# A change to a kernel

A Trainium2 kernel in raw Bass. Each change is traced through the code before it is run; then its result is given, and at the end why.

## The inputs

The reference program's inputs, by name, type and shape:

~~~text
dense_ctx: float32 [1024, 16]
ids: int32 [1024, 32]
tbl_0: float32 [1000, 16]
tbl_1: float32 [1000, 16]
tbl_2: float32 [1000, 16]
tbl_3: float32 [1250, 16]
tbl_4: float32 [12500, 16]
tbl_5: float32 [125000, 16]
tbl_6: float32 [125000, 16]
tbl_7: float32 [1250, 16]
tbl_8: float32 [1000, 16]
tbl_9: float32 [1250, 16]
tbl_10: float32 [1250, 16]
tbl_11: float32 [125000, 16]
tbl_12: float32 [1000, 16]
tbl_13: float32 [1000, 16]
tbl_14: float32 [12500, 16]
tbl_15: float32 [125000, 16]
tbl_16: float32 [12500, 16]
tbl_17: float32 [125000, 16]
tbl_18: float32 [125000, 16]
tbl_19: float32 [12500, 16]
tbl_20: float32 [1250, 16]
tbl_21: float32 [1000, 16]
tbl_22: float32 [125000, 16]
tbl_23: float32 [1000, 16]
tbl_24: float32 [1000, 16]
tbl_25: float32 [12500, 16]
tbl_26: float32 [1250, 16]
tbl_27: float32 [1000, 16]
tbl_28: float32 [12500, 16]
tbl_29: float32 [1000, 16]
tbl_30: float32 [1000, 16]
tbl_31: float32 [1000, 16]
W_top1: float32 [208, 512]
b_top1: float32 [512]
W_top2: float32 [512, 256]
b_top2: float32 [256]
W_top3: float32 [256, 1]
L0_rec_W0: float32 [32, 32, 64]
L0_rec_W1: float32 [32, 64, 64]
L0_rec_W2: float32 [32, 64, 64]
~~~

## The kernel

This version passes the check below.

~~~python
import concourse.bass as bass
from concourse import mybir
from contextlib import ExitStack
B, M, D, K = 1024, 32, 16, 64
P = 128
CHUNKS = B // P
COLS = D * P
HALF = COLS // 2
BLK = HALF // 2
TILES = M * K // P
STEPS = TILES // 2
DMA_STEPS = (0, 2, 4, 6)
EARLY_STEPS = tuple(s for s in DMA_STEPS if s < 6)
LATE_STEPS = tuple(s for s in DMA_STEPS if s >= 6)
PE_STEPS = tuple(s for s in range(STEPS) if s not in DMA_STEPS)
SHIFTS = 4
L1_TILES = M // 2 // SHIFTS + 1
L1_LAST = M // 2
SLOTS = 4
H1, H2 = 512, 256
QUART = COLS // 4
SOON, NEXT = 14, 8
SPREADS = 4 * len(PE_STEPS)
def spread_times():
    times = []
    for j in range(SPREADS):
        s = PE_STEPS[j // 4]
        at = max([2 * s + 3] + [t + 1 for t in times[-1:]])
        assert at <= 16 + 2 * s - 2
        times.append(at)
    return times
TIMES = spread_times()
HEAD = sum(t < TILES for t in TIMES)
def head(q):
    return {TIMES[j]: [("spread", q, j)] for j in range(HEAD)}
def tail(q):
    return {TIMES[j] - TILES: [("spread", q, j)] for j in range(HEAD, SPREADS)}
def spread_at(j):
    return 2 * PE_STEPS[j // 4] + j % 4 // 2, j % 2
def with_next(at, extra):
    at = {k: list(v) for k, v in at.items()}
    for pos, job in extra:
        at.setdefault(pos, []).append(job)
    return at
AFTER = max([TIMES[j] - TILES for j in range(HEAD, SPREADS)], default=-1) + 1
PLAN = [tail(0),
        with_next(head(1), [(5, ("parts", 0)), (6, ("parts", 1)), (7, ("x0", 0)), (8, ("x0", 1))]),
        with_next(tail(1), [(AFTER, ("parts", 2)), (AFTER + 1, ("parts", 3)),
                            (AFTER + 2, ("x0", 2)), (AFTER + 3, ("x0", 3))]),
        head(0)]
PLAN_LAST = [tail(0), head(1), tail(1), {}]
def in_order(plan):
    return [job for at in plan for k in sorted(at) for job in at[k]]
JOBS = in_order(PLAN)
JOBS_LAST = in_order(PLAN_LAST)
JOBS_FIRST = [("parts", i) for i in range(4)] + [("x0", i) for i in range(4)] + \
             [("spread", 0, j) for j in range(HEAD)]
assert len(JOBS) % 2 == 0
def build(nc, ids, tables, dense_t, ident, select, w0a, w0b, w1, w2, wt1, bt1, wt2, bt2, wt3, out):
    fp32, bf16, i32 = mybir.dt.float32, mybir.dt.bfloat16, mybir.dt.int32
    ALU = mybir.AluOpType
    ACT = mybir.ActivationFunctionType
    with ExitStack() as ctx:
        def sb(name, shape, dt=fp32):
            return ctx.enter_context(nc.sbuf_tensor(name, shape, dt))
        def ps(name, shape):
            return ctx.enter_context(nc.psum_tensor(name, shape, fp32))
        def sem(name):
            return ctx.enter_context(nc.semaphore(name))
        scratch = nc.dram_tensor("x0_scratch", (CHUNKS, 2 * M, COLS), fp32, kind="Internal").ap()
        ids_all = sb("ids_all", [P, CHUNKS + 1, M], i32)
        idx = sb("idx", [P, M], i32)
        rows = sb("rows", [P, M * D])
        rest = sb("rest", [P, M * D])
        parts = sb("parts", [P, 3, M * D], bf16)
        x0rep = sb("x0rep", [P, COLS])
        x0parts = sb("x0parts", [3 * M, COLS], bf16)
        x0shift = sb("x0shift", [P, L1_TILES, HALF])
        spread = sb("spread", [P, TILES, HALF])
        prod = sb("prod", [P, SLOTS, 2, HALF])
        prod1 = sb("prod1", [P, L1_TILES, HALF])
        w_1 = sb("w_1", [P, L1_TILES, K])
        w_1b = sb("w_1b", [P, L1_TILES, K])
        w_2 = sb("w_2", [P, TILES, K])
        w_3 = sb("w_3", [P, TILES, K])
        identb = sb("identb", [P, P], bf16)
        sel = sb("sel", [3 * M, 2 * len(PE_STEPS) + 1, P], bf16)
        relu_out = [sb(f"relu_out{l}", [P, BLK]) for l in range(3)]
        half_sum = sb("half_sum", [P, 2 * P])
        pair_sum = sb("pair_sum", [P, 3, P])
        last_sum = sb("last_sum", [P, P])
        z = sb("z", [P, 3, B])
        b_1 = sb("b_1", [P, H1 // P])
        b_2 = sb("b_2", [P, H2 // P])
        w_top3 = sb("w_top3", [P, H2 // P])
        y = x0rep[0:1, 0:B]
        w_top1 = sb("w_top1", [P, 3, H1])
        w_topd = sb("w_topd", [D, H1])
        w_top2 = sb("w_top2", [P, H1 // P, H2])
        dense = sb("dense", [D, B])
        h_1 = [prod[:, 2 * i, :, :].rearrange("p a n -> p (a n)").rearrange("p (t n) -> p t n", n=BLK)
               for i in range(2)]
        h_2 = [prod[:, 2 * i + 1, 0, :].rearrange("p (t n) -> p t n", n=BLK) for i in range(2)]
        SEL = 2 * len(PE_STEPS)
        flat = prod[:, :, :, :].rearrange("p s a n -> p (s a n)")
        sel_f32 = flat[0:3 * M, 0:(SEL + 1) * P]
        identf = flat[:, (SEL + 1) * P:(SEL + 2) * P]
        acc = [ps(f"acc{i}", [P, BLK]) for i in range(2)]
        staged = [ps(f"staged{i}", [P, BLK]) for i in range(2)]
        x1 = ps("x1", [P, HALF])
        x2 = ps("x2", [P, HALF])
        ids_in = sem("ids_in")
        consts_in = sem("consts_in")
        w1_in = sem("w1_in")
        w23_in = sem("w23_in")
        small_in = sem("small_in")
        tower_in = sem("tower_in")
        ids_padded = sem("ids_padded")
        idx_set = sem("idx_set")
        gathered = sem("gathered")
        split = sem("split")
        cast_done = sem("cast_done")
        w1_zeroed = sem("w1_zeroed")
        w1_folded = sem("w1_folded")
        filled = sem("filled")
        emptied = sem("emptied")
        scratch_in = [sem(f"scratch_in{i}") for i in range(2)]
        shift_in = sem("shift_in")
        spread_in = {s: sem(f"spread_in{s}") for s in DMA_STEPS}
        prod1_ready = sem("prod1_ready")
        prod1_free = sem("prod1_free")
        prod_ready = sem("prod_ready")
        prod_free = sem("prod_free")
        x1_ready = sem("x1_ready")
        x2_ready = sem("x2_ready")
        relu_ready = [sem(f"relu_ready{l}") for l in range(3)]
        relu_free = [sem(f"relu_free{l}") for l in range(3)]
        summed = sem("summed")
        passed = sem("passed")
        h1_mm, h1_out, h2_mm, h2_out = sem("h1_mm"), sem("h1_out"), sem("h2_mm"), sem("h2_out")
        y_mm, y_out, stored = sem("y_mm"), sem("y_out"), sem("stored")
        def job_no(c, job, jobs=JOBS):
            return len(JOBS_FIRST) + len(JOBS) * c + jobs.index(job)
        def spread_done(c, q, s, jobs):
            j = 4 * PE_STEPS.index(s) + 3
            if q == 1 or j >= HEAD:
                return 2 + job_no(c, ("spread", q, j), jobs) + 1
            if isinstance(c, int) and c == 0:
                return 2 + JOBS_FIRST.index(("spread", 0, j)) + 1
            return 2 + job_no(c - 1, ("spread", 0, j)) + 1
        def x0parts_done(c, i):
            if isinstance(c, int) and c == 0:
                return 2 + JOBS_FIRST.index(("parts", i)) + 1
            return 2 + job_no(c - 1, ("parts", i)) + 1
        def products_made(stage, i):
            return (STEPS + 1) * stage + i + 1
        FIRST_SUMS, SUMS = 1, 9
        block = ctx.enter_context(nc.Block())
        @block.sync
        def _(sp):
            def held(semaphore, value):
                sp.wait_ge(semaphore, value)
                sp.sem_inc(passed, 1)
            sp.dma_start(ids_all[:, 0:CHUNKS, :], ids.rearrange("(c p) m -> p c m", p=P)).then_inc(ids_in, 16)
            sp.dma_start(identf, ident).then_inc(consts_in, 16)
            sp.dma_start(sel_f32.rearrange("p (t n) -> p t n", n=P),
                         select).then_inc(consts_in, 16)
            sp.dma_start(w_1[:, 0:4, :], w0a[:, 0:4, :]).then_inc(w1_in, 16)
            sp.dma_start(w_1[0:L1_LAST, 4, :], w0a[0:L1_LAST, 4, :]).then_inc(w1_in, 16)
            sp.wait_ge(w1_zeroed, 1)
            sp.dma_start(w_1b[M:P, 0, :], w0b[M:P, 0, :]).then_inc(w1_in, 16)
            sp.dma_start(w_1b[:, 1:4, :], w0b[:, 1:4, :]).then_inc(w1_in, 16)
            sp.dma_start(w_1b[0:L1_LAST, 4, :], w0b[0:L1_LAST, 4, :]).then_inc(w1_in, 16)
            for w_sb, w_dram in ((w_2, w1), (w_3, w2)):
                for a in range(2):
                    sp.dma_start(w_sb[K * a:K * a + K, :, :],
                                 w_dram.rearrange("(t a) h k -> a h t k", a=2)[a]).then_inc(w23_in, 16)
            sp.dma_start(b_1[:, :], bt1.rearrange("(t p) -> p t", p=P), allow_slow_non_contiguous=True).then_inc(small_in, 16)
            sp.dma_start(b_2[:, :], bt2.rearrange("(t p) -> p t", p=P), allow_slow_non_contiguous=True).then_inc(small_in, 16)
            sp.dma_start(w_top3[:, :], wt3.rearrange("(t p) o -> p (t o)", p=P), allow_slow_non_contiguous=True).then_inc(small_in, 16)
            def store_x0(c, q, done):
                held(emptied, done)
                sp.dma_start(scratch[c, :, q * HALF:(q + 1) * HALF],
                             x0rep[0:2 * M, q * HALF:(q + 1) * HALF]).then_inc(scratch_in[q], 16)
            def load_shifts(c, q, pair):
                held(scratch_in[q], 16 * (c + 1))
                if not (isinstance(pair, int) and pair == 0):
                    held(prod1_ready, L1_TILES * pair)
                for g in range(SHIFTS):
                    at = scratch[c, g, q * HALF:(q + 1) * HALF]
                    src = bass.AP(tensor=at.tensor, offset=at.offset,
                                  ap=[[COLS, M], [SHIFTS * COLS, 4], [1, HALF]])
                    sp.dma_start(x0shift[M * g:M * g + M, 0:4, :], src).then_inc(shift_in, 16)
                sp.dma_start(x0shift[0:L1_LAST, 4, :],
                             scratch[c, M // 2:M // 2 + L1_LAST, q * HALF:(q + 1) * HALF]).then_inc(shift_in, 16)
            def load_spread(c, q, steps, stage):
                held(scratch_in[q], 16 * (c + 1))
                for s in steps:
                    if stage is not None:
                        held(prod_ready, products_made(stage, s + (s == STEPS - 1)))
                    for a in range(2):
                        at = scratch[c, 4 * s + a, q * HALF:(q + 1) * HALF]
                        src = bass.AP(tensor=at.tensor, offset=at.offset,
                                      ap=[[0, K], [2 * COLS, 2], [1, HALF]])
                        sp.dma_start(spread[K * a:K * a + K, 2 * s:2 * s + 2, :], src).then_inc(spread_in[s], 16)
            def load_tower():
                for a in range(2):
                    sp.dma_start(w_top1[K * a:K * a + K, :, :],
                                 wt1[0:3 * K, :].rearrange("(l p) n -> p l n", p=K)).then_inc(tower_in, 16)
                sp.dma_start(w_topd[:, :], wt1[3 * K:3 * K + D, :]).then_inc(tower_in, 16)
                sp.dma_start(w_top2[:, :, :], wt2.rearrange("(t p) n -> p t n", p=P)).then_inc(tower_in, 16)
                sp.dma_start(dense[:, :], dense_t).then_inc(tower_in, 16)
            store_x0(0, 0, 2 + 6)
            load_shifts(0, 0, 0)
            load_spread(0, 0, DMA_STEPS, None)
            store_x0(0, 1, 2 + 8)
            load_shifts(0, 1, 1)
            load_tower()
            with sp.Fori(0, CHUNKS - 1) as c:
                load_spread(c, 1, EARLY_STEPS, 4 * c + 1)
                store_x0(c + 1, 0, 2 + job_no(c, ("x0", 1)) + 1)
                load_spread(c, 1, LATE_STEPS, 4 * c + 1)
                load_shifts(c + 1, 0, 2 * c + 2)
                store_x0(c + 1, 1, 2 + job_no(c, ("x0", 3)) + 1)
                load_shifts(c + 1, 1, 2 * c + 3)
                load_spread(c + 1, 0, DMA_STEPS, 4 * c + 3)
            load_spread(CHUNKS - 1, 1, DMA_STEPS, 4 * (CHUNKS - 1) + 1)
            sp.wait_ge(y_out, 2)
            sp.dma_start(out.rearrange("b o -> o b"), y[:, :]).then_inc(stored, 16)
            sp.wait_ge(stored, 16)
        @block.gpsimd
        def _(pool):
            def held(semaphore, value):
                pool.wait_ge(semaphore, value)
                pool.sem_inc(passed, 1)
            def set_idx(c):
                nc.gpsimd.tensor_copy(idx[:, :], ids_all[:, c, :]).then_inc(idx_set, 1)
            def gather(fields):
                for m in fields:
                    nc.gpsimd.indirect_dma_start(
                        rows[:, m * D:(m + 1) * D], None, tables[m],
                        bass.IndirectOffsetOnAxis(ap=idx[:, m:m + 1], axis=0)).then_inc(gathered, 16)
            def split_rows(c, parts_read=0, first=False):
                held(gathered, 16 * M * (c + 1))
                if not first:
                    held(filled, parts_read)
                nc.gpsimd.tensor_copy(parts[:, 0, :], rows[:, :]).then_inc(split, 1)
                pool.wait_ge(split, 4 * c + 1)
                nc.gpsimd.tensor_tensor(rest[:, :], rows[:, :], parts[:, 0, :], ALU.subtract).then_inc(split, 1)
                held(split, 4 * c + 2)
                nc.gpsimd.tensor_copy(parts[:, 1, :], rest[:, :]).then_inc(split, 1)
                pool.wait_ge(split, 4 * c + 3)
                nc.gpsimd.tensor_tensor(parts[:, 2, :], rest[:, :], parts[:, 1, :], ALU.subtract).then_inc(split, 1)
            def layer_1(c, q, x0_done):
                pair = 2 * c + q
                pool.wait_ge(emptied, x0_done)
                pool.wait_ge(shift_in, 16 * (SHIFTS + 1) * (pair + 1))
                for j in range(L1_TILES):
                    n = P if j < L1_TILES - 1 else L1_LAST
                    pool.wait_ge(prod1_free, L1_TILES * pair + j + 1)
                    nc.gpsimd.tensor_tensor(prod1[0:n, j, :], x0rep[0:n, q * HALF:(q + 1) * HALF],
                                            x0shift[0:n, j, :], ALU.mult).then_inc(prod1_ready, 1)
            def sum_d(c, q, layer, so_far):
                r = relu_out[layer]
                pair = 2 * c + q
                pool.wait_ge(summed, so_far)
                pool.wait_ge(relu_ready[layer], pair + (2 if layer == 2 else 1))
                nc.gpsimd.tensor_tensor(half_sum[:, :], r[:, 0:2 * P], r[:, 2 * P:4 * P],
                                        ALU.add).then_inc(relu_free[layer], 1)
                pool.wait_ge(relu_free[layer], pair + 2)
                to = pair_sum[:, layer, :] if q == 0 else last_sum[:, :]
                nc.gpsimd.tensor_tensor(to, half_sum[:, 0:P], half_sum[:, P:2 * P], ALU.add).then_inc(summed, 1)
                if q == 1:
                    held(summed, so_far + 1)
                    nc.gpsimd.tensor_tensor(z[:, layer, bass.ts(c, P)], pair_sum[:, layer, :],
                                            last_sum[:, :], ALU.add).then_inc(summed, 1)
            pool.sem_inc(relu_free[0], 1)
            pool.sem_inc(relu_free[1], 1)
            pool.sem_inc(relu_free[2], 1)
            nc.gpsimd.memset(ids_all[:, CHUNKS, :], 0).then_inc(ids_padded, 1)
            pool.wait_ge(ids_padded, 1)
            pool.wait_ge(ids_in, 16)
            set_idx(0)
            pool.wait_ge(idx_set, 1)
            gather(range(M))
            split_rows(0, first=True)
            set_idx(1)
            pool.wait_ge(idx_set, 2)
            pool.wait_ge(split, 4)
            gather(range(SOON + NEXT))
            layer_1(0, 1, 2 + 8)
            gather(range(SOON + NEXT, M))
            sum_d(0, 0, 0, 0)
            def chunk(c, last):
                sums = FIRST_SUMS + SUMS * c
                if not last:
                    split_rows(c + 1, parts_read=len(JOBS_FIRST) + len(JOBS) * c)
                    set_idx(c + 2)
                    held(idx_set, c + 3)
                    held(split, 4 * (c + 2))
                    gather(range(SOON))
                sum_d(c, 0, 1, sums)
                sum_d(c, 1, 0, sums + 1)
                if not last:
                    layer_1(c + 1, 0, 2 + job_no(c, ("x0", 1)) + 1)
                    gather(range(SOON, SOON + NEXT))
                sum_d(c, 0, 2, sums + 3)
                sum_d(c, 1, 1, sums + 4)
                if not last:
                    layer_1(c + 1, 1, 2 + job_no(c, ("x0", 3)) + 1)
                    sum_d(c + 1, 0, 0, sums + 6)
                    gather(range(SOON + NEXT, M))
                    sum_d(c, 1, 2, sums + 7)
                else:
                    sum_d(c, 1, 2, sums + 6)
            with pool.Fori(0, CHUNKS - 1) as c:
                chunk(c, False)
            chunk(CHUNKS - 1, True)
            pool.wait_ge(gathered, 16 * M * (CHUNKS + 1))
        @block.vector
        def _(dve):
            nc.vector.memset(w_1b[0:M, 0, :], 0.0).then_inc(w1_zeroed, 1)
            dve.wait_ge(consts_in, 32)
            nc.vector.tensor_copy(identb[:, :], identf).then_inc(cast_done, 1)
            nc.vector.tensor_copy(sel[:, :, :].rearrange("p t n -> p (t n)"), sel_f32).then_inc(cast_done, 1)
            dve.wait_ge(w1_in, 80)
            dve.wait_ge(w1_zeroed, 1)
            nc.vector.tensor_tensor(w_1[:, 0:4, :], w_1[:, 0:4, :], w_1b[:, 0:4, :], ALU.add).then_inc(w1_folded, 1)
            nc.vector.tensor_tensor(w_1[0:L1_LAST, 4, :], w_1[0:L1_LAST, 4, :], w_1b[0:L1_LAST, 4, :],
                                    ALU.add).then_inc(w1_folded, 1)
            dve.wait_ge(cast_done, 2)
            def products(n, s, x):
                dve.wait_ge(prod_free, n + 1)
                if s < STEPS - 1:
                    nc.vector.tensor_tensor(prod[:, s % SLOTS, :, :], spread[:, 2 * s:2 * s + 2, :],
                                            x[:, :].rearrange("p (a n) -> p a n", a=1).to_broadcast([P, 2, HALF]),
                                            ALU.mult).then_inc(prod_ready, 1)
                else:
                    for a in range(2):
                        nc.vector.tensor_tensor(prod[:, s % SLOTS, a, :], spread[:, 2 * s + a, :], x[:, :],
                                                ALU.mult).then_inc(prod_ready, 1)
            dve.wait_ge(emptied, 2 + 6)
            dve.wait_ge(shift_in, 16 * (SHIFTS + 1))
            for j in range(L1_TILES):
                n = P if j < L1_TILES - 1 else L1_LAST
                nc.vector.tensor_tensor(prod1[0:n, j, :], x0rep[0:n, 0:HALF], x0shift[0:n, j, :],
                                        ALU.mult).then_inc(prod1_ready, 1)
            def chunk(c, jobs):
                for q in range(2):
                    n = 4 * STEPS * c + 2 * STEPS * q
                    dve.wait_ge(x1_ready, 2 * c + q + 1)
                    for s in range(STEPS):
                        if s in DMA_STEPS:
                            dve.wait_ge(spread_in[s], 32 * (2 * c + q + 1))
                        else:
                            dve.wait_ge(emptied, spread_done(c, q, s, jobs))
                        products(n + s, s, x1)
                    dve.wait_ge(x2_ready, 2 * c + q + 1)
                    for s in range(STEPS):
                        products(n + STEPS + s, s, x2)
            with dve.Fori(0, CHUNKS - 1) as c:
                chunk(c, JOBS)
            chunk(CHUNKS - 1, JOBS_LAST)
        @block.scalar
        def _(act):
            act.sem_inc(emptied, 2)
            act.sem_inc(relu_ready[2], 1)
            def empty(n, bank, job):
                src = staged[bank % 2]
                act.wait_ge(filled, n + 1)
                if job[0] == "spread":
                    t, blk = spread_at(job[2])
                    nc.scalar.activation(spread[:, t, blk * BLK:(blk + 1) * BLK], src[:, :],
                                         ACT.Copy).then_inc(emptied, 1)
                elif job[0] == "x0":
                    i = job[1]
                    nc.scalar.activation(x0rep[:, i * QUART:(i + 1) * QUART], src[:, :],
                                         ACT.Copy).then_inc(emptied, 1)
                else:
                    i = job[1]
                    nc.scalar.activation(x0parts[:, i * QUART:(i + 1) * QUART],
                                         src[0:3 * M, 0:QUART // 2].bitcast(bf16), ACT.Copy).then_inc(emptied, 1)
            def twice(bank, to, ready, layer, pair):
                for blk in range(2):
                    for half in range(2):
                        last = nc.scalar.activation(to[K * half:K * half + K, blk * BLK:(blk + 1) * BLK],
                                                    acc[bank][K * blk:K * blk + K, :], ACT.Relu)
                last.then_inc(ready, 1)
                once(bank, layer, pair)
            def once(bank, layer, pair):
                act.wait_ge(relu_free[layer], pair + 1)
                nc.scalar.activation(relu_out[layer][:, :], acc[bank][:, :], ACT.Relu).then_inc(relu_ready[layer], 1)
            def contracted(c, stage):
                act.wait_ge(prod_free, SLOTS + 4 * STEPS * c + STEPS * (stage + 1))
            def contracted_1(pair):
                act.wait_ge(prod1_free, L1_TILES * (pair + 2))
            for n, job in enumerate(JOBS_FIRST):
                empty(n, n, job)
            contracted_1(0)
            twice(1, x1, x1_ready, 0, 0)
            def chunk(c, plan, last):
                base, k = len(JOBS_FIRST) + len(JOBS) * c, 0
                def stage_jobs(at):
                    nonlocal k
                    for pos in sorted(at):
                        for job in at[pos]:
                            if job in (("x0", 0), ("x0", 2)):
                                q = job[1] // 2
                                act.wait_ge(prod1_ready, L1_TILES * (2 * c + q + 1))
                                act.wait_ge(scratch_in[q], 16 * (c + 1))
                            empty(base + k, len(JOBS_FIRST) + k, job)
                            k += 1
                stage_jobs(plan[0])
                contracted(c, 0)
                twice(0, x2, x2_ready, 1, 2 * c)
                contracted_1(2 * c + 1)
                twice(1, x1, x1_ready, 0, 2 * c + 1)
                stage_jobs(plan[1])
                contracted(c, 1)
                once(0, 2, 2 * c)
                stage_jobs(plan[2])
                contracted(c, 2)
                twice(1, x2, x2_ready, 1, 2 * c + 1)
                if not last:
                    contracted_1(2 * c + 2)
                    twice(0, x1, x1_ready, 0, 2 * c + 2)
                stage_jobs(plan[3])
                contracted(c, 3)
                once(0 if last else 1, 2, 2 * c + 1)
            with act.Fori(0, CHUNKS - 1) as c:
                chunk(c, PLAN, False)
            chunk(CHUNKS - 1, PLAN_LAST, True)
            act.wait_ge(small_in, 48)
            for i in range(2):
                act.wait_ge(h1_mm, i + 1)
                for t in range(H1 // P):
                    last = nc.scalar.activation(h_1[i][:, t, :], (x1, x2)[t // 2][:, (t % 2) * BLK:(t % 2 + 1) * BLK],
                                                ACT.Relu, bias=b_1[:, t:t + 1])
                last.then_inc(h1_out, 1)
                act.wait_ge(h2_mm, i + 1)
                for t in range(H2 // P):
                    last = nc.scalar.activation(h_2[i][:, t, :], acc[t][:, :], ACT.Relu, bias=b_2[:, t:t + 1])
                last.then_inc(h2_out, 1)
                act.wait_ge(y_mm, i + 1)
                nc.scalar.activation(y[:, i * BLK:(i + 1) * BLK], staged[i][0:1, :], ACT.Copy).then_inc(y_out, 1)
        @block.tensor
        def _(pe):
            pe.sem_inc(prod1_free, L1_TILES)
            pe.sem_inc(prod_free, SLOTS)
            def job_matmuls(c, n, bank, job):
                to = staged[bank % 2]
                if job == ("parts", 0):
                    pe.wait_ge(split, 4 * (c + 1))
                if job[0] == "x0":
                    pe.wait_ge(emptied, x0parts_done(c, job[1]))
                pe.wait_ge(emptied, n + 1)
                if job[0] == "spread":
                    _, q, j = job
                    col = q * HALF + (j % 2) * BLK
                    nc.tensor.matmul(to[:, :], sel[:, j // 2, :], x0parts[:, col:col + BLK],
                                     start=True, stop=True).then_inc(filled, 1)
                elif job[0] == "x0":
                    nc.tensor.matmul(to[:, :], sel[:, SEL, :], x0parts[:, job[1] * QUART:(job[1] + 1) * QUART],
                                     start=True, stop=True).then_inc(filled, 1)
                else:
                    for i in range(4):
                        d = 4 * job[1] + i
                        src = parts[:, 0, d:d + 1]
                        three = bass.AP(tensor=src.tensor, offset=src.offset,
                                        ap=[list(src.ap[0]), [D, 3 * M]])
                        last = nc.tensor.transpose(to[0:3 * M, i * P // 2:(i + 1) * P // 2].bitcast(bf16), three,
                                                   identb[:, :])
                    last.then_inc(filled, 1)
            def contract(bank, w, moving, start, stop):
                for blk in range(2):
                    last = nc.tensor.matmul(acc[bank][K * blk:K * blk + K, :], w,
                                            moving[:, blk * BLK:(blk + 1) * BLK], start=start, stop=stop)
                return last
            def layer_1(c, q, bank):
                for j in range(L1_TILES):
                    n = P if j < L1_TILES - 1 else L1_LAST
                    pe.wait_ge(prod1_ready, L1_TILES * (2 * c + q) + j + 1)
                    contract(bank, w_1[0:n, j, :], prod1[0:n, j, :], j == 0,
                             j == L1_TILES - 1).then_inc(prod1_free, 1)
            def layer(c, stage, bank, w, at, base, k):
                for i in range(TILES):
                    if i % 2 == 0:
                        pe.wait_ge(prod_ready, products_made(stage, i // 2))
                    elif i == TILES - 1:
                        pe.wait_ge(prod_ready, products_made(stage, STEPS))
                    last = contract(bank, w[:, i, :], prod[:, i // 2 % SLOTS, i % 2, :], i == 0, i == TILES - 1)
                    if i % 2 == 1:
                        last.then_inc(prod_free, 1)
                    for job in at.get(i, ()):
                        job_matmuls(c + 1, base + k, len(JOBS_FIRST) + k, job)
                        k += 1
                return k
            pe.wait_ge(consts_in, 32)
            pe.wait_ge(cast_done, 2)
            for n, job in enumerate(JOBS_FIRST):
                job_matmuls(0, n, n, job)
            pe.wait_ge(w1_folded, 2)
            layer_1(0, 0, 1)
            pe.wait_ge(w23_in, 64)
            def chunk(c, plan, last):
                base = len(JOBS_FIRST) + len(JOBS) * c
                stage = 4 * c
                pe.wait_ge(relu_ready[0], 2 * c + 1)
                k = layer(c, stage, 0, w_2, plan[0], base, 0)
                pe.wait_ge(relu_ready[2], 2 * c + 1)
                layer_1(c, 1, 1)
                pe.wait_ge(relu_ready[1], 2 * c + 1)
                k = layer(c, stage + 1, 0, w_3, plan[1], base, k)
                pe.wait_ge(relu_ready[0], 2 * c + 2)
                k = layer(c, stage + 2, 1, w_2, plan[2], base, k)
                pe.wait_ge(relu_ready[2], 2 * c + 2)
                if not last:
                    layer_1(c + 1, 0, 0)
                    pe.wait_ge(emptied, x0parts_done(c + 1, 3))
                    pe.wait_ge(relu_ready[1], 2 * c + 2)
                layer(c, stage + 3, 0 if last else 1, w_3, plan[3], base, k)
            with pe.Fori(0, CHUNKS - 1) as c:
                chunk(c, PLAN, False)
            chunk(CHUNKS - 1, PLAN_LAST, True)
            pe.wait_ge(tower_in, 80)
            pe.wait_ge(small_in, 48)
            pe.wait_ge(summed, FIRST_SUMS + SUMS * CHUNKS - 1)
            for i in range(2):
                if i:
                    pe.wait_ge(h1_out, i)
                cols = slice(i * BLK, (i + 1) * BLK)
                for t in range(H1 // P):
                    to = (x1, x2)[t // 2][:, (t % 2) * BLK:(t % 2 + 1) * BLK]
                    for l in range(3):
                        nc.tensor.matmul(to, w_top1[:, l, t * P:(t + 1) * P], z[:, l, cols],
                                         start=l == 0, stop=False)
                    last = nc.tensor.matmul(to, w_topd[:, t * P:(t + 1) * P], dense[:, cols], start=False, stop=True)
                last.then_inc(h1_mm, 1)
                pe.wait_ge(h1_out, i + 1)
                if i:
                    pe.wait_ge(h2_out, i)
                for t in range(H2 // P):
                    for s in range(H1 // P):
                        last = nc.tensor.matmul(acc[t][:, :], w_top2[:, s, t * P:(t + 1) * P], h_1[i][:, s, :],
                                                start=s == 0, stop=s == H1 // P - 1)
                last.then_inc(h2_mm, 1)
                pe.wait_ge(h2_out, i + 1)
                for s in range(H2 // P):
                    last = nc.tensor.matmul(staged[i][0:1, :], w_top3[:, s:s + 1], h_2[i][:, s, :],
                                            start=s == 0, stop=s == H2 // P - 1)
                last.then_inc(y_mm, 1)
def kernel(**inputs):
    import numpy as np
    import concourse.bacc as bacc
    from concourse.bass_utils import run_bass_kernel_spmd
    nc = bacc.Bacc("TRN2", target_bir_lowering=False, num_devices=1)
    arrays = {}
    def give(name, a):
        arrays[name] = np.ascontiguousarray(a)
        return nc.dram_tensor(name, arrays[name].shape, mybir.dt.from_np(arrays[name].dtype),
                              kind="ExternalInput").ap()
    w0 = np.asarray(inputs["L0_rec_W0"])
    g, m, j = np.meshgrid(np.arange(SHIFTS), np.arange(M), np.arange(L1_TILES), indexing="ij")
    h = (m + SHIFTS * j + g) % M
    tiles = [2 * s + a for s in PE_STEPS for a in range(2)]
    select = np.zeros((3, M, len(tiles) + 1, 2, K), np.float32)
    for i, t in enumerate(tiles):
        for a in range(2):
            select[:, 2 * t + a, i, a, :] = 1.0
    select[:, :, -1] = np.tile(np.eye(M, dtype=np.float32), (1, P // M)).reshape(M, 2, K)
    args = [give("ids", inputs["ids"]),
            [give(f"tbl_{i}", inputs[f"tbl_{i}"]) for i in range(M)],
            give("dense_t", np.asarray(inputs["dense_ctx"]).T),
            give("ident", np.eye(P, dtype=np.float32)),
            give("select", select.reshape(3 * M, len(tiles) + 1, P)),
            give("w0a", w0[m, h].reshape(P, L1_TILES, K)),
            give("w0b", w0[h, m].reshape(P, L1_TILES, K)),
            give("w1", inputs["L0_rec_W1"]), give("w2", inputs["L0_rec_W2"]),
            give("wt1", inputs["W_top1"]), give("bt1", inputs["b_top1"]),
            give("wt2", inputs["W_top2"]), give("bt2", inputs["b_top2"]),
            give("wt3", inputs["W_top3"])]
    out = nc.dram_tensor("y_out_dram", (B, 1), mybir.dt.float32, kind="ExternalOutput").ap()
    build(nc, *args, out)
    r = run_bass_kernel_spmd(nc, [arrays], core_ids=[0])
    return r.results[0]["y_out_dram"]
~~~

## The check

Each version is built for the chip and then run in the instruction-level simulator with its race detector on. The run must end, and the outputs must be finite and agree with the reference within bounds. A version can fail by a data race, a semaphore race, a deadlock, NaN or inf, wrong values, a read of memory that it has not written, or a refusal by the build. The simulator fills memory that was never written with NaN and refuses most reads of bytes that still belong to an earlier tile.

## Change 1, to the kernel above

~~~diff
--- before.py
+++ after.py
@@ -133,6 +133,7 @@
         prod_free = sem("prod_free")
         x1_ready = sem("x1_ready")
         x2_ready = sem("x2_ready")
+        x2b_ready = sem("x2b_ready")
         relu_ready = [sem(f"relu_ready{l}") for l in range(3)]
         relu_free = [sem(f"relu_free{l}") for l in range(3)]
         summed = sem("summed")
@@ -355,6 +356,11 @@
                         else:
                             dve.wait_ge(emptied, spread_done(c, q, s, jobs))
                         products(n + s, s, x1)
+                    dve.wait_ge(prod_free, SLOTS + n + STEPS)
+                    for half in range(2):
+                        nc.vector.tensor_scalar(x2[K * half:K * half + K, BLK:2 * BLK], acc[q][K:2 * K, :],
+                                                0.0, None, ALU.max).then_inc(x2b_ready, 1)
+                    dve.wait_ge(x2b_ready, 2 * (2 * c + q + 1))
                     dve.wait_ge(x2_ready, 2 * c + q + 1)
                     for s in range(STEPS):
                         products(n + STEPS + s, s, x2)
@@ -381,7 +387,7 @@
                     nc.scalar.activation(x0parts[:, i * QUART:(i + 1) * QUART],
                                          src[0:3 * M, 0:QUART // 2].bitcast(bf16), ACT.Copy).then_inc(emptied, 1)
             def twice(bank, to, ready, layer, pair):
-                for blk in range(2):
+                for blk in range(2 if layer == 0 else 1):
                     for half in range(2):
                         last = nc.scalar.activation(to[K * half:K * half + K, blk * BLK:(blk + 1) * BLK],
                                                     acc[bank][K * blk:K * blk + K, :], ACT.Relu)
~~~

### Trace

1. The hunks, in order.
   - A semaphore `x2b_ready` is added.
   - DVE, between the x1 and x2 products, waits on `prod_free`, issues two `tensor_scalar` max-with-0 instructions from `acc[q][64:128]` into `x2[0:64, 512:1024]` and `x2[64:128, 512:1024]`, then waits on `x2b_ready`.
   - ACT's `twice` writes both column blocks only when `layer == 0`; for layer 1 it writes only block 0 of x2.

2. Sizes. COLS = 2048, HALF = 1024, BLK = 512, TILES = 16, STEPS = 8. Each `acc` is 512 fp32, one bank; x1 and x2 take two banks each, `staged` two. That makes eight banks, unchanged. DVE writes x2's second bank and ACT its first, so these writes share no bank.

3. Is the bank right? `twice(0, x2, ...)` follows stage 0 and `twice(1, x2, ...)` follows stage 2, in both plans. `acc[q]` gives 0 and 1, matching.

4. Does `prod_free` certify the contraction? PE starts it at 4 and adds 8 per stage. For c=0, q=0 the wait is 4+0+8 = 12, the end of stage 0. For q=1, n=16 and the wait is 28, the end of stage 2. For c=3, q=1, n=112 and the wait is 124 = 4+8·15, the end of stage 14. For c=7, q=1, n=240: 252 = 4+8·31. These equal `contracted(c, 0)` and `contracted(c, 2)`. The increment sits on the block-1 matmul, and the Trainium skill's TensorE page says matmuls complete in program order.

5. `x2b_ready`: two increments per q. The waits are 2, 4, then 14+2 = 16 at c=3, q=1, and 32 at the last trip. Only DVE increments it, so no other increment can meet the wait. The wait also covers the same-engine read of x2 by the following products.

6. Could DVE hang? All x1 products are issued before the new wait, and PE's stage 2q needs only those plus jobs emptied by ACT. Neither needs x2b, so no cycle appears.

7. Can PE overwrite `acc[q]` under DVE's read? `relu_ready[1]` says nothing of DVE. But the next writer of acc[0] is stage 4c+1, whose first matmul waits `products_made(stage, 0)` = 9·(4c+1)+1. That product follows `x2b_ready` on DVE, so it is ordered. acc[1] at q=1: the next PE write is stage 4c+3, behind its own x2 product; in the last chunk that stage uses bank 0. The intervening `layer_1` uses the other bank each time.

8. Old x2 contents: their readers are earlier DVE products, which PE has contracted before this wait. In the tower PE overwrites x2 only after all products. Every x2 element is still written: ACT covers columns 0:512 on both partition halves, DVE 512:1024.

9. Operands: 64 partitions starting at 64 in, at 0 or 64 out; one PSUM tensor input, fp32 PSUM output, one immediate. DVE may read and write PSUM in 4-byte dtypes. Max with 0.0 equals the replaced Relu for finite sums.

10. What does ACT do at the same time? It passes the same `prod_free` threshold, reads `acc[bank][0:64]` twice, then `once` reads `acc[bank][:, :]`, all 128 partitions. The wait between them is `relu_free[layer] >= pair + 1`, which Pool raises by its opening `sem_inc` and then from an earlier `sum_d`. Does any wait order `once` against DVE's two reads of `acc[q][64:128]`? ACT never waits on `x2b_ready`, and DVE does not wait on `relu_ready[1]`. None.

11. Does that matter for two reads? They change no bytes. The Trainium skill's PSUM page, however, says two engines on the same bank and 32-partition quadrant at once raise `PSUM_COLLISION`, ScalarE-read with VectorE-read included. ACT's two reads take about 2·(172+512)/1.2 = 1140 ns and DVE's two about 2·(120+512)/0.96 = 1317 ns by the skill's cycle table. `once` can therefore enter quadrants 2 and 3 while DVE's second read is there. The block-0 reads use quadrants 0 and 1, so they clash only under a check by whole bank.

12. Weighing. Dataflow, counts and ordinary read/write ordering close; the values would be correct if read-read sharing were ignored. The riskiest access is DVE's read of `acc[q][K:2 * K, :]` beside `once` on the same bank, with no line ordering them. The forecast is a PSUM bank conflict, with the remaining doubt on whether the detector counts two reads.

Verdict before the run: it fails with a data race (chance of passing: 39 in 100).

### Result

The version failed with a data race.

~~~text
PsumBankConflict: PSUM bank conflict (core 0): Activation READ(acc0) and the earlier DVE READ(acc0) both use PSUM bank 0, partitions 64-95, and nothing orders them: the earlier instruction is DVE instruction #21 and engine Activation is only synchronized with DVE instructions through #19.
Prior Instruction I-992 : DVE TensorScalarPtr out=[dt.float32@x2_set+66048:[[1024, 64], [1, 512]]] in=[dt.float32@acc0_set+32768:[[512, 64], [1, 512]], 0] op0=AluOpType.max reverse0=False op1=AluOpType.bypass reverse1=False apply_transpose=False is_tensor_scalar_addr=False is_scalar_tensor_tensor=False is_tensor_tensor_scan=False negate_second_output=False  update:S[x2b_ready]++1
Current Instruction I-1308 : ACT Activation wait:S[relu_free1]>=R[Activation_tmp_1305] out=[dt.float32@relu_out1_set:[[512, 128], [1, 512]]] in=[dt.float32@acc0_set:[[512, 128], [1, 512]], 0, 1, 0] func=ActivationFunctionType.Relu  update:S[relu_ready1]++1
~~~

## Trying a fix

Steps 10 and 11 found it: I-1308 is `once` of layer 1 reading acc0, I-992 (#21) is DVE's second max, and #19 is DVE's last x1 product. ACT must wait for both `x2b_ready` increments before `once`; its block-0 reads use other quadrants.

~~~diff
--- before.py
+++ after.py
@@ -393,4 +393,6 @@
                                                     acc[bank][K * blk:K * blk + K, :], ACT.Relu)
                 last.then_inc(ready, 1)
+                if layer == 1:
+                    act.wait_ge(x2b_ready, 2 * (pair + 1))
                 once(bank, layer, pair)
             def once(bank, layer, pair):
~~~

The count 2 * (pair + 1) equals DVE's own threshold, 2 at the first pair and 32 at the last, so both reads end before `once`. Later increments follow DVE's own wait. DVE needs only the x1 products and the `prod_free` count that ACT has already passed, so no cycle forms. What remains is another bank pairing hidden behind the first; acc and x2 accesses recount cleanly by quadrant. Chance of passing: 90 in 100.

The patched version passed the check.

The run confirms the patch: bank order and counts pass the check in the simulator, though the patched version was not run on a chip. It cures the fault. Both DVE reads touch quadrants 2 and 3, so waiting for both increments adds no needless order. The patch gives up the overlap of the layer-1 `once` with those reads; DVE still fills block 1 of x2.

## Why change 1 failed

The rule is in the message and in the Trainium skill's PSUM page: two engines on one bank and quadrant need ordering, reads included. In the passing kernel the same `once` was safe because ACT alone read `acc` there, in its own queue.

A chip would be harmed when the reads overlap: the PSUM page reports a collision error and mostly wrong data for ScalarE-read with VectorE-read (not run here).

The trace in hindsight. Step 10 decided it and step 11 supplied the read-read rule. The "only" in step 6 leaves out PE's wait on `relu_ready[0]` ahead of stage 2q; ACT raises that semaphore without needing that pair's `x2b_ready`, so there is no cycle in the failing version or in the patched version. The `prod_free` values 12, 28, 124 and 252, the `x2b_ready` values 2, 4, 16 and 32, and the bank mapping all recount. The durations in step 11 apply the skill's PSUM-to-SBUF row to instructions that write PSUM, so the actual overlap in time is an estimate; the conflict needs only the missing order. The result settles the doubt left in step 12: the checker does count two reads. It places the conflict in quadrant 2, within the quadrants of step 11, and not in the block-0 reads.

To carry over. When part of a PSUM evacuation moves to a second engine, list every access that the first engine still makes to a bank and quadrant that the new instructions read or write. Find the wait that orders each against the new instructions, because two reads on one bank and quadrant also conflict. Accesses in other quadrants need no such order.
